# A change to a kernel

A Trainium2 kernel in raw Bass. Each change is traced through the code before it is run; then its result is given, and at the end why.

## The inputs

From the reference program:

~~~python
kernel_name = 'mk_xattn_ffn_d1_seqx_r4_8a6e81'
~~~

The reference program's inputs, by name, type and shape:

~~~text
x: float32 [16, 256, 256]
ctx_768: float32 [16, 77, 192]
L0_xattn_Wq: float32 [256, 512]
L0_xattn_Wk: float32 [192, 512]
L0_xattn_Wv: float32 [192, 512]
L0_xattn_Wo: float32 [512, 256]
L0_xattn_bo: float32 [256]
L0_ffn_wqkv: float32 [2, 256, 1536]
L0_ffn_q_scale: float32 [2, 64]
L0_ffn_k_scale: float32 [2, 64]
L0_ffn_wo: float32 [2, 512, 256]
L0_ffn_ln_g: float32 [2, 256]
L0_ffn_ln_b: float32 [2, 256]
L0_ffn_w1: float32 [2, 256, 1364]
L0_ffn_b1: float32 [2, 1364]
L0_ffn_w2: float32 [2, 682, 256]
L0_ffn_b2: float32 [2, 256]
~~~

## The kernel

This version passes the check below. Parts that the changes do not touch are left out, as marked.

~~~python
from contextlib import ExitStack
import numpy as np
import concourse.bass as bass
from concourse import mybir
F32 = mybir.dt.float32
F32R = mybir.dt.float32r
ALU = mybir.AluOpType
ACT = mybir.ActivationFunctionType
AX = mybir.AxisListType
P = 128
SEQS, T, D = 16, 256, 256
NT = T // P
KC = D // P
HEADS, DH = 8, 64
INNER = HEADS * DH
IC = INNER // P
CTX, CD = 77, 192
LAYERS = 2
ITEMS = LAYERS * SEQS
HID = int(D * 4 * 2 / 3)
FC = -(-HID // P)
TAIL = HID - (FC - 1) * P
TAIL_G = 64
W1C = 2 * (FC - 1) + 1
QKV = 3 * INNER
EPS = 1e-5
# ... lines 27 to 29 left out
MASKED = -1e30
FAR = 3e38
# ... lines 32 to 39 stand in the diff
    base = (half + 0.4 * DH) / (1.4 * DH)
    power = (np.arange(T, dtype=np.float32) - T // 2) / float(WINDOW // 2)
    scale = (base[None, :] ** power[:, None]).astype(np.float32)
    cos, sin = np.cos(freq.astype(np.float32)), np.sin(freq.astype(np.float32))
    q = scale * np.float32(QK_SCALE)
# ... lines 45 to 54 left out
    return np.eye(P, dtype=np.float32)
def at(n, per, k):
    if isinstance(n, int):
        return n * per + k
    i, c = n
    return i * (2 * per) + (c * per + k)
def of_parity(n):
    return 16 * (n // 2 + 1) if isinstance(n, int) else n[0] * 16 + 16 * (n[1] // 2 + 1)
def plus(n, d):
    return n + d if isinstance(n, int) else (n[0], n[1] + d)
def index(n):
    return n if isinstance(n, int) else n[0] * 2 + n[1]
def later(n):
    return not (isinstance(n, int) and n == 0)
def build(nc, x, ctx_in, xwq, xwk, xwv, xwo, xbo, wqkv, qsc, ksc, wo, lng, lnb, w1, b1, w2, b2, rope, mask, ident, out):
    ctx = ExitStack()
    with ctx:
        def sb(name, shape, dt=F32, where=ctx):
            return where.enter_context(nc.sbuf_tensor(name, shape, dt))
        def sem(name):
            return ctx.enter_context(nc.semaphore(name))
        y_dram = nc.dram_tensor("y_state", (SEQS, P, NT, D), F32, kind="Internal").ap()
        x1_dram = nc.dram_tensor("x1_state", (SEQS, P, NT, D), F32, kind="Internal").ap()
        pb = ctx.enter_context(nc.psum_tensor("pb", [P, 8, 512], F32))
        ones_at = sb("ones_at", [P, P])
        id_f = ones_at[:]
        mask_t = sb("mask_t", [P, 2, P])
        half_neg = sb("half_neg", [P, 2 * HEADS])
        eps_t = sb("eps_t", [P, NT])
        cos_t = sb("cos_t", [P, LAYERS, NT, 2, DH])
        sin_t = sb("sin_t", [P, LAYERS, NT, 2, DH])
# ... lines 86 to 89 left out
        wqkv_hi = sb("wqkv_hi", [P, KC, QKV], F32R)
        wqkv_lo = sb("wqkv_lo", [P, KC, QKV], F32R)
        wo_hi = sb("wo_hi", [P, IC, D], F32R)
        wo_lo = sb("wo_lo", [P, IC, D], F32R)
        w1_hi = sb("w1_hi", [P, KC, W1C, P], F32R)
        w1_lo = sb("w1_lo", [P, KC, W1C, P], F32R)
        w2_hi = sb("w2_hi", [P, FC, D], F32R)
# ... lines 97 to 102 stand in the diff
        x_mv = sb("x_mv", [P, 2, NT, 2])
        x_ve = sb("x_ve", [P, 2, NT])
        x_rs = sb("x_rs", [P, 2, NT])
        X = ExitStack()
        rope_raw = sb("rope_raw", [P, 2, NT, 2, DH], where=X)
        bo_t = sb("bo_t", [P, D], where=X)
# ... lines 109 to 124 stand in the diff
        x_nm = sb("x_nm", [P, XUNITS, 4], where=X)
        x_sum = sb("x_sum", [P, XUNITS, 4], where=X)
        x_inv = sb("x_inv", [P, XUNITS, 4], where=X)
        xo_hi = sb("xo_hi", [P, IC, D], F32R, X)
        xo_lo = sb("xo_lo", [P, IC, D], F32R, X)
# ... lines 130 to 135 stand in the diff
        r_sin = sb("r_sin", [P, NT, 2 * INNER], where=L)
        n_sq = sb("n_sq", [P, NT, 2 * HEADS], where=L)
        n_cl = sb("n_cl", [P, NT, 2 * HEADS], where=L)
        n_inv = sb("n_inv", [P, NT, 2 * HEADS], where=L)
        qk_t = sb("qk_t", [P, 2, IC, T], where=L)
# ... lines 141 to 161 left out
        qk_sq = sb("qk_sq", [P, 2 * INNER], where=L)
        x_cur = sb("x_cur", [P, NT, D], where=L)
        x_res = sb("x_res", [P, NT, D], where=L)
        x_orig = sb("x_orig", [P, NT, D], where=L)
        xt_hi = sb("xt_hi", [P, 2 * T + 1], F32R, L)
# ... lines 167 to 183 stand in the diff
        x_ptr, x_ptc, x_av = sem("x_ptr"), sem("x_ptc"), sem("x_av")
        x_ohi, x_olo, x_wo = sem("x_ohi"), sem("x_olo"), sem("x_wo")
        x_res1, y_bst, y_bmv, y_eps, y_rst, y_norm = [sem(n) for n in (
            "x_res1", "y_bst", "y_bmv", "y_eps", "y_rst", "y_norm")]
        x1_store, y_store = sem("x1_store"), sem("y_store")
        tail_w, tail_load = sem("tail_w"), sem("tail_load")
# ... lines 190 to 201 left out
        dve_bst, dve_bmv, pool_eps, pool_rst, dve_h = [sem(n) for n in ("dve_bst", "dve_bmv", "pool_eps", "pool_rst", "dve_h")]
        pe_ht, act_h, dve_hhi, dve_hlo = sem("pe_ht"), sem("act_h"), sem("dve_hhi"), sem("dve_hlo")
        pe_w1, act_gelu, dve_hg, dve_hghi, pool_hglo = [sem(n) for n in ("pe_w1", "act_gelu", "dve_hg", "dve_hghi", "pool_hglo")]
        pe_w2, dve_x2 = sem("pe_w2"), sem("dve_x2")
        CONSTS = 0
        x_rows = x.rearrange("s (t p) d -> s p t d", p=P)
# ... lines 208 to 221 stand in the diff
            b = None if whole and not 1 <= g <= SEQS else plus(g, -1)
            d = None if whole and g < 2 else plus(g, -2)
            return a, b, d, (g if whole else g[1]) % 2
        def l_iterations(eng, run, between):
            for layer in range(LAYERS):
# ... lines 227 to 247 left out
        S_BANK = [3, 4, 3, 4, 3, 4]
        PT_BANK = [5, 7, 5, 7, 5, 2]
        QT_BANK = [5, 4, 1, 2]
# ... lines 251 to 260 left out
        block = ctx.enter_context(nc.Block())
        @block.sync
        def _(sp):
            nonlocal CONSTS
# ... lines 265 to 284 stand in the diff
            ]
            for layer in range(LAYERS):
# ... lines 287 to 296 left out
            CONSTS = 16 * len(consts)
            def load_b(layer):
                sp.dma_start(raw_b[:, 0:IC * D].rearrange("p (c n) -> p c n", c=IC),
                             wo[layer].rearrange("(c p) n -> p c n", p=P)).then_inc(raw_b_in, 16)
                sp.dma_start(raw_b[:, IC * D:(IC + FC) * D].rearrange("p (c n) -> p c n", c=FC),
                             w2[layer].rearrange("(c p) n -> p c n", p=P)).then_inc(raw_b_in, 16)
            def load_qkv(layer):
                sp.dma_start(raw_a[:].rearrange("p (c n) -> p c n", c=KC),
                             wqkv[layer].rearrange("(c p) n -> p c n", p=P)).then_inc(raw_a_in, 16)
# ... lines 306 to 344 stand in the diff
                sp.wait_ge(w_lo, WEIGHT["w20" if layer == 0 else "w21"])
                sp.dma_start(w2_hi[rest, FC - 1].bitcast(F32), w2_lo[rest, FC - 1].bitcast(F32)).then_inc(tail_w, 16)
# ... lines 347 to 359 left out
            def run_l(g, layer=None):
                a, b, c, d, par = l_roles(g)
                if has_next(a):
                    sp.wait_ge(pe_xt, at(a, 1, 1))
                    sp.dma_start(x_cur[:], one(y_dram, seq_of(plus(a, 1), layer))).then_inc(cur_load, 16)
# ... lines 365 to 371 stand in the diff
                    if b is not None:
                        sp.dma_start(x_res[:], one(y_dram, seq_of(b, layer))).then_inc(res_load, 16)
                    if layer_of(c, layer) == LAYERS - 1:
                        if later(plus(c, -SEQS)):
                            sp.wait_ge(pool_x1b, at(plus(c, -1), 1, 1))
                        sp.dma_start(x_orig[:], one(x1_dram, seq_of(c, layer))).then_inc(orig_load, 16)
                if d is not None:
# ... lines 379 to 381 left out
                    dst = out_rows if layer_of(d, layer) == LAYERS - 1 else y_dram
# ... lines 383 to 391 left out
        def _(pe):
            def bank(b):
                return pb[:, b]
            def split_product(dst, pairs):
                for n, (s_hi, s_lo, m_hi, m_lo) in enumerate(pairs):
                    for k, (s, m) in enumerate(((s_hi, m_hi), (s_hi, m_lo), (s_lo, m_hi))):
                        mm = pe.matmul(dst, s, m, start=(n == 0 and k == 0),
                                       stop=(n == len(pairs) - 1 and k == 2))
                return mm
            def turn_x(n):
                pe.wait_ge(cur_load, at(n, 16, 16))
                for c in range(KC):
                    for t in range(NT):
# ... lines 405 to 432 stand in the diff
                pe.wait_ge(x_pn, at(b, XUNITS, u + 1))
                if u >= 2:
                    pe.wait_ge(x_ptc, at(b, XUNITS, u - 1))
                for k in range(4):
                    mm = pe.transpose(pb[0:CTX, u % 2, k * P:k * P + P], x_p[:, u, k, :], id_f)
                mm.then_inc(x_ptr, 1)
            def x_values(b, par, t):
# ... lines 440 to 442 left out
                for k in range(4):
                    for odd in range(2):
                        h = 2 * k + odd
                        r, col = odd * DH, (k % 2) * T + t * P
                        mm = pe.matmul(pb[r:r + DH, 6 + k // 2, col:col + P], x_v[0:CTX, par, h * DH:h * DH + DH],
                                       x_pt[0:CTX, 2 * t + odd, k, :], start=True, stop=True)
                mm.then_inc(x_av, 1)
            def x_out(a, d):
                if isinstance(d, int) and d == 0:
# ... lines 452 to 459 stand in the diff
                                       [(xo_hi_t[:, c, rows], xo_lo_t[:, c, rows], xo_hi[:, c], xo_lo[:, c])
                                        for c in range(IC)])
                mm.then_inc(x_wo, 1)
            def x_queries(a):
                pe.wait_ge(x_thi, at(a, 1, 1))
                pe.wait_ge(x_tlo, at(a, 1, 1))
                for c in range(IC):
                    cols = slice(c * P, c * P + P)
                    mm = split_product(pb[:, 4 + c // 2, (c % 2) * T:(c % 2) * T + T],
                                       [(xq_hi[:, k, cols], xq_lo[:, k, cols], xn_hi[:, k], xn_lo[:, k])
# ... lines 470 to 492 stand in the diff
                if isinstance(g, int) and g == SEQS + 1:
                    turn_x(0)
                if d is not None:
                    x_out(a, d)
                if a is not None:
                    x_queries(a)
                if b is not None:
                    x_scores(b, was, 1)
                    x_probs(b, 0)
# ... lines 502 to 520 stand in the diff
                if (t, part) == (0, 1):
                    pe.wait_ge(act_xhi, at(a, 1, 1))
# ... lines 523 to 535 left out
                cols = slice(part * INNER, part * INNER + INNER)
                mm = split_product(bank(b), [(xt_hi[:, c * T + t * P:c * T + t * P + P],
# ... lines 538 to 540 left out
            def turn_h(b, c):
# ... lines 542 to 544 left out
                for k in range(KC):
                    for t in range(NT):
                        mm = pe.transpose(pb[:, 3, k * T + t * P:k * T + t * P + P], h_n[:, t, k * P:k * P + P], id_f)
# ... lines 548 to 669 left out
            def run_l(g, layer=None):
# ... lines 671 to 732 left out
                    turn_qk(a, b, c, 3)
                if b is not None:
# ... lines 735 to 741 stand in the diff
        @block.scalar
# ... lines 743 to 772 stand in the diff
                    act.wait_ge(x_ptr, at(plus(b, -1), XUNITS, u + 1))
                for k in range(4):
                    e = nc.scalar.activation(x_p[:, u, k, :], pb[:, 2 + u % 2, k * P:k * P + CTX], ACT.Exp,
                                             bias=x_nm[:, u, k:k + 1], scale=1.0, accum_out=x_sum[:, u, k:k + 1])
                e.then_inc(x_exp, 1)
            def x_probs_copy(b, u):
                act.wait_ge(x_ptr, at(b, XUNITS, u + 1))
                nc.scalar.activation(x_pt[0:CTX, u].rearrange("p k n -> p (k n)"), pb[0:CTX, u % 2],
                                     ACT.Copy).then_inc(x_ptc, 1)
            def run_x(g):
# ... lines 783 to 809 stand in the diff
                    x_probs_copy(b, 2)
                    x_probs_copy(b, 3)
                    act.wait_ge(x_av, at(b, NT, NT))
                    for k in range(2):
                        nc.scalar.activation(xo_hi_t[:, 2 * k:2 * k + 2].rearrange("p c t -> p (c t)"), pb[:, 6 + k],
# ... lines 815 to 825 stand in the diff
                nc.scalar.activation(dst, pb[:, 3].rearrange("p (c t) -> p c t", c=KC), ACT.Copy).then_inc(act_xhi, 1)
            def square(a, t, part):
# ... lines 828 to 875 left out
            def copy_qk(a, k):
                act.wait_ge(pe_qkt, at(a, 4, k + 1))
                nc.scalar.activation(qk_t[:, k // 2, 2 * (k % 2):2 * (k % 2) + 2].rearrange("p c t -> p (c t)"),
                                     pb[:, QT_BANK[k]], ACT.Copy).then_inc(act_qkt, 1)
            def next_weights(g, m):
# ... lines 881 to 887 stand in the diff
                                             raw_a[:].rearrange("p (c n) -> p c n", c=KC)[:, :, cols], ACT.Copy)
                    if m == 2:
                        e.then_inc(w_hi, 1)
                if g == SEQS + 1 and m == 0:
                    act.wait_ge(raw_b_in, 64)
# ... lines 893 to 950 left out
            def between(g):
# ... lines 952 to 958 stand in the diff
        @block.vector
        def _(dve):
            def split_lo(name, src, hi, lo):
                dve.wait_ge(w_hi, WEIGHT[name])
                nc.vector.tensor_tensor(lo, src, hi.bitcast(F32), ALU.subtract).then_inc(w_lo, 1)
# ... lines 964 to 988 left out
            def x_turned_lo(a):
                dve.wait_ge(x_thi, at(a, 1, 1))
                nc.vector.tensor_tensor(xn_lo[:].rearrange("p c t -> p (c t)"), pb[:, 0],
                                        xn_hi[:].rearrange("p c t -> p (c t)").bitcast(F32),
                                        ALU.subtract).then_inc(x_tlo, 1)
            def x_maxes(b, u):
                dve.wait_ge(x_s, at(b, XUNITS, u + 1))
                nc.vector.tensor_reduce(x_nm[:, u], pb[:, 2 + u % 2].rearrange("p (k n) -> p k n", k=4)[:, :, 0:CTX],
                                        AX.X, ALU.max, negate=True).then_inc(x_max, 1)
            def x_norm_probs(b, u):
                dve.wait_ge(x_exp, at(b, XUNITS, u + 1))
                nc.vector.reciprocal(x_inv[:, u], x_sum[:, u]).then_inc(x_rec, 1)
# ... lines 1001 to 1016 stand in the diff
                    x_norm_probs(b, 0)
# ... lines 1018 to 1037 left out
                if d is not None:
# ... lines 1039 to 1042 left out
                    for t in range(NT):
                        e = nc.vector.tensor_scalar(y_x[:, t], x1_x[:, t], x_mv[:, 1, t, 0:1], x_rs[:, 1, t:t + 1],
                                                    ALU.subtract, ALU.mult)
                    e.then_inc(y_norm, 1)
                if b is not None:
                    x_norm_probs(b, 2)
                if ahead:
# ... lines 1050 to 1060 stand in the diff
                        hi = xo_hi_t[:, 2 * k:2 * k + 2].rearrange("p c t -> p (c t)")
                        nc.vector.tensor_tensor(xo_lo_t[:, 2 * k:2 * k + 2].rearrange("p c t -> p (c t)"), pb[:, 6 + k],
# ... lines 1063 to 1080 stand in the diff
                if later(c):
                    dve.wait_ge(pool_x1b, at(plus(c, -1), 1, 1))
# ... lines 1083 to 1174 left out
            def run_l(g, layer=None):
# ... lines 1176 to 1252 left out
                if isinstance(g, int) and g == SEQS - 1:
                    split_lo("qkv1", raw_a[:].rearrange("p (c n) -> p c n", c=KC), wqkv_hi[:], wqkv_lo[:])
                if isinstance(g, int) and g == SEQS + 2:
                    split_lo("w21", raw_b[:, IC * D:].rearrange("p (c n) -> p c n", c=FC), w2_hi[:], w2_lo[:])
            def between(g):
# ... lines 1258 to 1272 stand in the diff
                pool.wait_ge(s_eps, at(n, 1, 1))
                nc.gpsimd.tensor_tensor(out, eps_out, half_neg[:, 0:NT], ALU.pow).then_inc(s_out, 1)
            def x_bias_rows(a, par):
                pool.wait_ge(x_load[par], of_parity(a))
                nc.gpsimd.tensor_tensor(x_b[:, par], x_in[:, par], bo_t[:].unsqueeze(1).broadcast_to([P, NT, D]),
                                        ALU.add).then_inc(x_bias, 1)
            def run_x(g):
                a, b, d, par = x_roles(g)
# ... lines 1281 to 1297 stand in the diff
                pool.wait_ge(dve_cl, at(a, NT, t + 1))
                nc.gpsimd.tensor_tensor(n_inv[:, t], n_cl[:, t], half_neg[:], ALU.pow).then_inc(pool_inv, 1)
# ... lines 1300 to 1345 left out
def kernel(x, ctx_768, L0_xattn_Wq, L0_xattn_Wk, L0_xattn_Wv, L0_xattn_Wo, L0_xattn_bo, L0_ffn_wqkv, L0_ffn_q_scale,
# ... lines 1347 to 1349 left out
    def rows_padded(w, rows):
        w = np.asarray(w)
        p = np.zeros(w.shape[:-2] + (rows,) + w.shape[-1:], w.dtype)
        p[..., :w.shape[-2], :] = w
        return p
# ... lines 1355 to 1358 left out
    for m in range(FC):
        n = P if m < FC - 1 else TAIL
        for part in range(2):
            src = slice(part * HID + m * P, part * HID + m * P + n)
            chunk, to = (2 * m + part, 0) if m < FC - 1 else (W1C - 1, part * TAIL_G)
            w1_p[:, :, chunk, to:to + n] = w1[:, :, src]
            b1_p[:, to:to + n, part, m] = b1[:, src]
    w2 = rows_padded(L0_ffn_w2, FC * P)
    tail = w2[:, HID - TAIL:HID]
    w2[:, HID:HID + TAIL] = tail
    w2[:, HID + TAIL + 1:HID + 2 * TAIL + 1] = tail
# ... lines 1370 to 1378 stand in the diff
        "w1": w1_p.reshape(LAYERS, D, W1C * P), "b1": b1_p,
        "w2": w2, "b2": np.asarray(L0_ffn_b2)[0],
# ... lines 1381 to 1391 left out
~~~

## The check

Each version is built for the chip and then run in the instruction-level simulator with its race detector on. The run must end, and the outputs must be finite and agree with the reference within bounds. A version can fail by a data race, a semaphore race, a deadlock, NaN or inf, wrong values, a read of memory that it has not written, or a refusal by the build. The simulator fills memory that was never written with NaN and refuses most reads of bytes that still belong to an earlier tile. The race detector takes semaphore waits and drains, with what follows from them, as order. Queue order serves between TensorE's matmuls and transposes, except in the row-tile case below; on another engine it does not order a compute instruction's write after an earlier compute instruction's read, whatever the distance. It also counts as data races, when nothing orders them, two engines on one PSUM bank and 32-partition quadrant, reads included; two matmuls from different row tiles of one tiling mode into one bank and quadrant; and two Pool instructions in which different Q7 cores both read or both write the same 16 partitions, the cores being counted from each operand's start partition. A wait on an engine's compute instruction covers its earlier compute instructions. Most reads of SBUF or PSUM bytes last written under another tensor's name are refused, padding included.

## Change 1, to the kernel above

~~~diff
--- before.py
+++ after.py
@@ -32,8 +32,11 @@
 UNITS = 6
 XUNITS = 4
 SHIFT_PIECES = [(0, 112), (112, 15)]
+GROUP = 4
+GROUPS = SEQS // GROUP
+GCTX = GROUP * CTX
 WEIGHT = {name: n + 1 for n, name in enumerate(
-    ["xq", "xo", "wo0", "w20", "qkv0", "w10", "qkv1", "wo1", "w11", "w21"])}
+    ["xq", "xk", "xv", "xo", "wo0", "w20", "q0", "k0", "v0", "w10a", "w10b", "w10c", "qkv1", "wo1", "w11", "w21"])}
 def rope_tables():
     half = np.arange(0, DH, 2, dtype=np.float32)
     freq = np.arange(T, dtype=np.float32)[:, None] * (1.0 / 10000.0 ** (half / DH))[None, :]
@@ -97,6 +100,8 @@
         w2_lo = sb("w2_lo", [P, FC, D], F32R)
         raw_a = sb("raw_a", [P, KC * QKV])
         raw_b = sb("raw_b", [P, (IC + FC) * D])
+        xk_raw = raw_a[:, 2 * KC * INNER:3 * KC * INNER].rearrange("p (c n) -> p c n", c=2)
+        xv_raw = raw_b[:, 0:2 * INNER].rearrange("p (c n) -> p c n", c=2)
         x2 = sb("x2", [P, 2, NT, D])
         x1_x, y_x = x2[:, 0], x2[:, 1]
         x_st = sb("x_st", [P, 2, NT, 6])
@@ -109,16 +114,12 @@
         sc_t = sb("sc_t", [P, LAYERS, 2, 2, DH], where=X)
         xq_hi = sb("xq_hi", [P, KC, INNER], F32R, X)
         xq_lo = sb("xq_lo", [P, KC, INNER], F32R, X)
-        xk_w = sb("xk_w", [P, 2, INNER], where=X)
-        xv_w = sb("xv_w", [P, 2, INNER], where=X)
         x_in = sb("x_in", [P, 2, NT, D], where=X)
-        c_in = sb("c_in", [P, 2, D], where=X)
         xn = sb("xn", [P, NT, D], where=X)
         xn_hi = sb("xn_hi", [P, KC, T], F32R, X)
         xn_lo = sb("xn_lo", [P, KC, T], F32R, X)
-        c_t = sb("c_t", [P, 2, CTX], where=X)
         xq_t = sb("xq_t", [P, 2, IC, T], where=X)
-        xk_t = sb("xk_t", [P, 2, IC, CTX], where=X)
+        xk_t = sb("xk_t", [P, 2, IC, GCTX], where=X)
         x_v = sb("x_v", [P, 2, INNER], where=X)
         x_p = sb("x_p", [P, XUNITS, 4, CTX], where=X)
         x_pt = sb("x_pt", [P, XUNITS, 4, P], where=X)
@@ -130,6 +131,13 @@
         xo_hi_t = sb("xo_hi_t", [P, IC, T], F32R, X)
         xo_lo_t = sb("xo_lo_t", [P, IC, T], F32R, X)
         x_b = sb("x_b", [P, 2, NT, D], where=X)
+        xk_hi = sb("xk_hi", [P, 2, INNER], F32R, X)
+        xk_lo = sb("xk_lo", [P, 2, INNER], F32R, X)
+        xv_hi = sb("xv_hi", [P, 2, INNER], F32R, X)
+        xv_lo = sb("xv_lo", [P, 2, INNER], F32R, X)
+        c_hi = sb("c_hi", [P, 2, 2, GCTX], F32R, X)
+        c_lo = sb("c_lo", [P, 2, GCTX], F32R, X)
+        c_raw = sb("c_raw", [P, 2, GCTX], where=X)
         X.close()
         L = ctx.enter_context(ExitStack())
         r_cos = sb("r_cos", [P, NT, 2 * INNER], where=L)
@@ -167,17 +175,18 @@
         xt_lo = sb("xt_lo", [P, 2 * T + 1], F32R, L)
         id_in, const_in = sem("id_in"), sem("const_in")
         raw_a_in, raw_b_in = sem("raw_a_in"), sem("raw_b_in")
+        xq_in, xk_in, xv_in, bo_in = sem("xq_in"), sem("xk_in"), sem("xv_in"), sem("bo_in")
         w_hi, w_lo = sem("w_hi"), sem("w_lo")
         const_made = sem("const_made")
         zero_made = sem("zero_made")
-        x_load, c_load = [sem(f"x_load{u}") for u in range(2)], [sem(f"c_load{u}") for u in range(2)]
+        x_load, c_load = [sem(f"x_load{u}") for u in range(2)], sem("c_load")
         x_bst, x_bmv = sem("x_bst"), sem("x_bmv")
         x_eps, x_rst = sem("x_eps"), sem("x_rst")
         x_norm = sem("x_norm")
         x_bias = sem("x_bias")
-        x_tr, c_tr = sem("x_tr"), sem("c_tr")
+        x_tr = sem("x_tr")
         x_thi, x_tlo = sem("x_thi"), sem("x_tlo")
-        c_cp = sem("c_cp")
+        c_rounded, c_rest = sem("c_rounded"), sem("c_rest")
         x_pq, x_pk, x_pv = sem("x_pq"), sem("x_pk"), sem("x_pv")
         x_cq, x_ck, x_cv = sem("x_cq"), sem("x_ck"), sem("x_cv")
         x_s, x_max, x_exp, x_rec, x_pn = sem("x_s"), sem("x_max"), sem("x_exp"), sem("x_rec"), sem("x_pn")
@@ -208,14 +217,11 @@
         out_rows = out.rearrange("s (t p) d -> s p t d", p=P)
         def one(t, n):
             return t[bass.ds(n, 1)].rearrange("o p t d -> p (o t) d")
-        def x_iterations(eng, run):
-            for g in range(3):
+        def x_iterations(run):
+            for g in range(SEQS + 2):
                 run(g)
-            with eng.Fori(1, SEQS // 2 - 1) as i:
-                for u in range(2):
-                    run((i, u + 1))
-            for g in range(SEQS - 1, SEQS + 2):
-                run(g)
+        def next_keys(a):
+            return ((a - 1) // GROUP + 1, (a - 1) % GROUP) if a is not None and 1 <= a <= SEQS - GROUP else None
         def x_roles(g):
             whole = isinstance(g, int)
             a = None if whole and g >= SEQS else g
@@ -265,20 +271,24 @@
             def load_x(n):
                 par = (n if isinstance(n, int) else n[1]) % 2
                 sp.dma_start(x_in[:, par], one(x_rows, index(n))).then_inc(x_load[par], 16)
-                sp.dma_start(c_in[0:CTX, par, 0:CD],
-                             ctx_in[bass.ds(index(n), 1)].rearrange("o s d -> s (o d)")).then_inc(c_load[par], 16)
-            sp.wait_ge(zero_made, 1)
+            def load_c(group):
+                if group:
+                    sp.wait_ge(c_rest, group)
+                sp.dma_start(c_raw[:], ctx_in[:, :, group * GCTX:(group + 1) * GCTX].rearrange("c p n -> p c n")).then_inc(c_load, 16)
+            def load_kv(w, to, done):
+                sp.dma_start(to, w.rearrange("(c p) n -> p c n", p=P)).then_inc(done, 16)
             load_x(0)
             sp.dma_start(ones_at[:], ident).then_inc(id_in, 16)
             sp.dma_start(raw_a[:, 0:KC * INNER].rearrange("p (c n) -> p c n", c=KC),
-                         xwq.rearrange("(c p) n -> p c n", p=P)).then_inc(raw_a_in, 16)
+                         xwq.rearrange("(c p) n -> p c n", p=P)).then_inc(xq_in, 16)
+            load_kv(xwk, xk_raw, xk_in)
+            load_c(0)
+            load_kv(xwv, xv_raw, xv_in)
+            load_x(1)
+            sp.dma_start(bo_t[:], xbo.partition_broadcast(P)).then_inc(bo_in, 16)
             sp.dma_start(raw_a[:, KC * INNER:KC * INNER + IC * D].rearrange("p (c n) -> p c n", c=IC),
                          xwo.rearrange("(c p) n -> p c n", p=P)).then_inc(raw_a_in, 16)
-            load_x(1)
             consts = [
-                (xk_w[:], xwk.rearrange("(c p) n -> p c n", p=P)),
-                (xv_w[:], xwv.rearrange("(c p) n -> p c n", p=P)),
-                (bo_t[:], xbo.partition_broadcast(P)),
                 (mask_t[:], mask),
                 (rope_raw[:], rope),
                 (b2_t[:], b2.partition_broadcast(P)),
@@ -306,39 +316,40 @@
             def load_w1(layer):
                 sp.dma_start(raw_a[:, 0:KC * W1C * P].rearrange("p (c n) -> p c n", c=KC),
                              w1[layer].rearrange("(c p) n -> p c n", p=P)).then_inc(raw_a_in, 16)
-            load_b(0)
             def run_x(g):
                 a, b, d, par = x_roles(g)
+                if g == 0:
+                    load_c(1)
+                    sp.wait_ge(w_lo, WEIGHT["xv"])
+                    load_b(0)
+                if g in (GROUP, 2 * GROUP):
+                    load_c(g // GROUP + 1)
                 if d is not None:
-                    sp.wait_ge(x_res1, at(d, 1, 1))
-                    sp.dma_start(one(x1_dram, index(d)), x1_x).then_inc(x1_store, 16)
-                    sp.wait_ge(y_norm, at(d, 1, 1))
-                    sp.dma_start(one(y_dram, index(d)), y_x).then_inc(y_store, 16)
-                if not isinstance(g, int) or g < SEQS - 2:
-                    sp.wait_ge(x_norm, at(a, 1, 1))
-                    sp.wait_ge(x_bias, at(a, 1, 1))
-                    sp.wait_ge(c_tr, at(a, 1, 1))
-                    load_x(plus(a, 2))
-                if isinstance(g, int) and g == 0:
+                    sp.wait_ge(x_res1, d + 1)
+                    sp.dma_start(one(x1_dram, d), x1_x).then_inc(x1_store, 16)
+                    sp.wait_ge(y_norm, d + 1)
+                    sp.dma_start(one(y_dram, d), y_x).then_inc(y_store, 16)
+                if g < SEQS - 2:
+                    sp.wait_ge(x_norm, a + 1)
+                    sp.wait_ge(x_bias, a + 1)
+                    load_x(a + 2)
+                if g == 0:
                     sp.wait_ge(w_lo, WEIGHT["xo"])
                     load_qkv(0)
-                if isinstance(g, int) and g == 1:
-                    sp.wait_ge(w_lo, WEIGHT["qkv0"])
+                if g == 4:
+                    sp.wait_ge(w_lo, WEIGHT["w20"])
+                    load_b(1)
+                if g == 6:
+                    sp.wait_ge(w_lo, WEIGHT["v0"])
                     load_w1(0)
-                    load_b(1)
-                if isinstance(g, int) and g == SEQS - 1:
+                if g == SEQS - 1:
                     sp.wait_ge(y_store, 16 * (SEQS - 2))
+                    sp.wait_ge(x_pv, SEQS)
                     sp.dma_start(x_cur[:], one(y_dram, 0)).then_inc(cur_load, 16)
                     sp.dma_start(x_res[:], one(y_dram, 0)).then_inc(res_load, 16)
-                    sp.wait_ge(w_lo, WEIGHT["w10"])
+                    sp.wait_ge(w_lo, WEIGHT["w10c"])
                     load_qkv(1)
-            for g in range(3):
-                run_x(g)
-            with sp.Fori(1, SEQS // 2 - 2) as i:
-                for u in range(2):
-                    run_x((i, u + 1))
-            for g in range(SEQS - 3, SEQS + 2):
-                run_x(g)
+            x_iterations(run_x)
             second, third = slice(TAIL, 2 * TAIL), slice(2 * TAIL + 1, 3 * TAIL + 1)
             rest = slice(TAIL, 2 * TAIL + 1)
             def tail_weights(layer):
@@ -365,7 +376,7 @@
                 if isinstance(d, int) and d == SEQS:
                     tail_weights(1)
                 if isinstance(g, int) and g == 2:
-                    sp.wait_ge(zero_made, 2)
+                    sp.wait_ge(zero_made, 1)
                 if c is not None:
                     sp.wait_ge(dve_x1, at(c, 1, 1))
                     shift_down(c)
@@ -405,28 +416,24 @@
                         mm = pe.transpose(pb[:, 3, c * T + t * P:c * T + t * P + P], x_cur[:, t, c * P:c * P + P], id_f)
                 mm.then_inc(pe_xt, 1)
             pe.wait_ge(id_in, 16)
-            def x_turn(a, par):
+            def x_turn(a):
                 pe.wait_ge(x_norm, at(a, 1, 1))
                 for c in range(KC):
                     for t in range(NT):
                         mm = pe.transpose(pb[:, 0, c * T + t * P:c * T + t * P + P], xn[:, t, c * P:c * P + P], id_f)
                 mm.then_inc(x_tr, 1)
-                pe.wait_ge(c_load[par], of_parity(a))
-                for c in range(2):
-                    mm = pe.transpose(pb[:, 1, c * P:c * P + CTX], c_in[0:CTX, par, c * P:c * P + P],
-                                      id_f[0:CTX, 0:CTX])
-                mm.then_inc(c_tr, 1)
             def x_scores(b, par, t):
                 if t == 0:
                     pe.wait_ge(x_cq, at(b, 2, 2))
-                    pe.wait_ge(x_ck, at(b, 1, 1))
+                    pe.wait_ge(x_ck, IC * (b // GROUP + 1))
                 else:
                     pe.wait_ge(x_exp, at(b, XUNITS, 2))
                 for k in range(4):
                     for odd in range(2):
                         r = odd * DH
                         mm = pe.matmul(pb[:, 2 + odd, k * P:k * P + CTX], xq_t[r:r + DH, par, k, t * P:t * P + P],
-                                       xk_t[r:r + DH, par, k, :], start=True, stop=True)
+                                       xk_t[r:r + DH, b // GROUP % 2, k, b % GROUP * CTX:(b % GROUP + 1) * CTX],
+                                       start=True, stop=True)
                         if k == 3:
                             mm.then_inc(x_s, 1)
             def x_probs(b, u):
@@ -452,8 +459,6 @@
                     pe.wait_ge(w_lo, WEIGHT["xo"])
                 pe.wait_ge(x_ohi, at(d, 2, 2))
                 pe.wait_ge(x_olo, at(d, 2, 2))
-                if a is not None:
-                    pe.wait_ge(c_cp, at(a, 1, 1))
                 for t in range(NT):
                     rows = slice(t * P, t * P + P)
                     mm = split_product(pb[:, 1, t * D:t * D + D],
@@ -470,23 +475,29 @@
                                         for k in range(KC)])
                     if c % 2:
                         mm.then_inc(x_pq, 1)
-            def x_keys_values(a):
-                if isinstance(a, int) and a == 0:
-                    pe.wait_ge(const_in, CONSTS)
-                pe.wait_ge(c_cp, at(a, 1, 1))
-                for c in range(IC):
-                    for k in range(2):
-                        mm = pe.matmul(pb[:, 6, c * P:c * P + CTX], xk_w[:, k, c * P:c * P + P], c_t[:, k, :],
-                                       start=(k == 0), stop=(k == 1))
-                mm.then_inc(x_pk, 1)
-                for k in range(2):
-                    mm = pe.matmul(pb[0:CTX, 7, :], c_t[:, k, :], xv_w[:, k, :], start=(k == 0), stop=(k == 1))
-                mm.then_inc(x_pv, 1)
+            def over_context(dst, pairs):
+                for k, (s, m) in enumerate(pairs):
+                    mm = pe.matmul(dst, s, m, start=(k == 0), stop=(k == 4))
+                return mm
+            def x_keys(group, c, b):
+                pe.wait_ge(c_rest, group + 1)
+                u, cols = group % 2, slice(c * P, c * P + P)
+                over_context(pb[:, b, 0:GCTX], [(xk_hi[:, 0, cols], c_hi[:, u, 0]), (xk_hi[:, 0, cols], c_lo[:, u]),
+                                                (xk_lo[:, 0, cols], c_hi[:, u, 0]), (xk_hi[:, 1, cols], c_hi[:, u, 1]),
+                                                (xk_lo[0:DH, 1, cols], c_hi[0:DH, u, 1])]).then_inc(x_pk, 1)
+            def x_values_of(a):
+                if a == 0:
+                    pe.wait_ge(w_lo, WEIGHT["xv"])
+                u, cols = a // GROUP % 2, slice(a % GROUP * CTX, (a % GROUP + 1) * CTX)
+                over_context(pb[0:CTX, 7, :], [(c_hi[:, u, 0, cols], xv_hi[:, 0]), (c_hi[:, u, 0, cols], xv_lo[:, 0]),
+                                               (c_lo[:, u, cols], xv_hi[:, 0]), (c_hi[:, u, 1, cols], xv_hi[:, 1]),
+                                               (c_hi[0:DH, u, 1, cols], xv_lo[0:DH, 1])]).then_inc(x_pv, 1)
+            FIRST_KEYS = [2, 3, 1, 6]
             def run_x(g):
                 a, b, d, par = x_roles(g)
                 was = 1 - par
                 if isinstance(g, int) and g == 0:
-                    x_turn(0, 0)
+                    x_turn(0)
                     pe.wait_ge(w_lo, WEIGHT["xq"])
                 if b is not None:
                     x_scores(b, was, 0)
@@ -502,19 +513,26 @@
                     if d is not None:
                         pe.wait_ge(x_res1, at(d, 1, 1))
                     x_probs(b, 1)
-                if a is not None:
-                    x_keys_values(a)
+                if a == 0:
+                    pe.wait_ge(w_lo, WEIGHT["xk"])
+                    for c in range(IC):
+                        x_keys(0, c, FIRST_KEYS[c])
+                if next_keys(a):
+                    x_keys(*next_keys(a), 6)
+                if a is not None:
+                    x_values_of(a)
                 if b is not None:
                     x_probs(b, 2)
                     x_probs(b, 3)
+                    if next_keys(a):
+                        pe.wait_ge(x_ck, IC + a)
                     if a is not None:
-                        pe.wait_ge(x_ck, at(a, 1, 1))
                         pe.wait_ge(x_cv, at(a, 1, 1))
                     for t in range(NT):
                         x_values(b, was, t)
                 if a is not None and not (isinstance(a, int) and a == SEQS - 1):
-                    x_turn(plus(a, 1), 1 - par)
-            x_iterations(pe, run_x)
+                    x_turn(plus(a, 1))
+            x_iterations(run_x)
             QKV_BANK = {(0, 0): 0, (0, 1): 1, (0, 2): 2, (1, 0): 0, (1, 1): 1, (1, 2): 2}
             def project(a, d, t, part):
                 b = QKV_BANK[t, part]
@@ -735,7 +753,8 @@
                     out_product(b, 1)
             def between(g):
                 if g == 0:
-                    pe.wait_ge(w_lo, WEIGHT["w10"])
+                    pe.wait_ge(w_lo, WEIGHT["w10c"])
+                    pe.wait_ge(zero_made, 1)
                 elif g == SEQS:
                     pe.wait_ge(w_lo, WEIGHT["qkv1"])
             l_iterations(pe, run_l, between)
@@ -743,30 +762,32 @@
         def _(act):
             def split_hi(name, src, dst):
                 nc.scalar.activation(dst, src, ACT.Copy).then_inc(w_hi, 1)
-            act.wait_ge(raw_a_in, 32)
-            split_hi("xq", raw_a[:, 0:KC * INNER].rearrange("p (c n) -> p c n", c=KC), xq_hi[:])
-            split_hi("xo", raw_a[:, KC * INNER:KC * INNER + IC * D].rearrange("p (c n) -> p c n", c=IC), xo_hi[:])
-            def split_third(g, m):
-                if not isinstance(g, int) or not 1 <= g <= 2:
-                    return
-                if g == 1:
+            def layer_weights(g):
+                if g == 2:
+                    act.wait_ge(raw_b_in, 32)
+                    split_hi("wo0", raw_b[:, 0:IC * D].rearrange("p (c n) -> p c n", c=IC), wo_hi[:])
+                if g == 3:
+                    split_hi("w20", raw_b[:, IC * D:].rearrange("p (c n) -> p c n", c=FC), w2_hi[:])
+                if 4 <= g < 7:
+                    act.wait_ge(raw_a_in, 32)
+                    cols = slice((g - 4) * INNER, (g - 3) * INNER)
+                    split_hi("qkv"[g - 4] + "0", raw_a[:].rearrange("p (c n) -> p c n", c=KC)[:, :, cols], wqkv_hi[:, :, cols])
+                if 8 <= g < 11:
                     act.wait_ge(raw_a_in, 48)
-                    cols = slice(m * INNER, m * INNER + INNER)
-                    e = nc.scalar.activation(wqkv_hi[:, :, cols], raw_a[:].rearrange("p (c n) -> p c n", c=KC)[:, :, cols],
-                                             ACT.Copy)
-                else:
-                    act.wait_ge(raw_a_in, 64)
-                    chunks = slice(m * 4, min(m * 4 + 4, W1C))
-                    e = nc.scalar.activation(w1_hi[:, :, chunks], raw_a[:, 0:KC * W1C * P].rearrange(
-                        "p (c m n) -> p c m n", c=KC, n=P)[:, :, chunks], ACT.Copy)
-                if m == 2:
-                    e.then_inc(w_hi, 1)
+                    chunks = slice((g - 8) * 4, min((g - 7) * 4, W1C))
+                    split_hi("w10" + "abc"[g - 8], raw_a[:, 0:KC * W1C * P].rearrange(
+                        "p (c m n) -> p c m n", c=KC, n=P)[:, :, chunks], w1_hi[:, :, chunks])
+            def c_round(group):
+                act.wait_ge(c_load, 16 * (group + 1))
+                if group >= 2:
+                    act.wait_ge(x_pv, GROUP * (group - 1))
+                nc.scalar.activation(c_hi[:, group % 2], c_raw[:], ACT.Copy).then_inc(c_rounded, 1)
             def x_turned(a):
                 act.wait_ge(x_tr, at(a, 1, 1))
                 nc.scalar.activation(xn_hi[:].rearrange("p c t -> p (c t)"), pb[:, 0], ACT.Copy).then_inc(x_thi, 1)
-                act.wait_ge(c_tr, at(a, 1, 1))
-                nc.scalar.activation(c_t[:], pb[:, 1, 0:2 * P].rearrange("p (c n) -> p c n", c=2)[:, :, 0:CTX],
-                                     ACT.Copy).then_inc(c_cp, 1)
+            def copy_keys(group, c, b):
+                act.wait_ge(x_pk, IC * group + c + 1)
+                nc.scalar.activation(xk_t[:, group % 2, c], pb[:, b, 0:GCTX], ACT.Copy).then_inc(x_ck, 1)
             def x_exps(b, u):
                 act.wait_ge(x_max, at(b, XUNITS, u + 1))
                 if later(b):
@@ -783,27 +804,33 @@
                 a, b, d, par = x_roles(g)
                 if isinstance(g, int) and g == 0:
                     x_turned(0)
+                    act.wait_ge(xq_in, 16)
+                    split_hi("xq", raw_a[:, 0:KC * INNER].rearrange("p (c n) -> p c n", c=KC), xq_hi[:])
+                    act.wait_ge(xk_in, 16)
+                    split_hi("xk", xk_raw, xk_hi[:])
+                    c_round(0)
+                    act.wait_ge(xv_in, 16)
+                    split_hi("xv", xv_raw, xv_hi[:])
                 if b is not None:
                     x_exps(b, 0)
                     x_exps(b, 1)
-                split_third(g, 0)
                 if a is not None:
                     for k in range(2):
                         act.wait_ge(x_pq, at(a, 2, k + 1))
                         nc.scalar.activation(xq_t[:, par, 2 * k:2 * k + 2].rearrange("p c t -> p (c t)"), pb[:, 4 + k],
                                              ACT.Copy, scale=DH ** -0.5).then_inc(x_cq, 1)
-                split_third(g, 1)
+                layer_weights(g)
                 if b is not None:
                     x_exps(b, 2)
                     x_probs_copy(b, 0)
-                split_third(g, 2)
-                if b is not None:
                     x_exps(b, 3)
                     x_probs_copy(b, 1)
-                if a is not None:
-                    act.wait_ge(x_pk, at(a, 1, 1))
-                    nc.scalar.activation(xk_t[:, par], pb[:, 6].rearrange("p (c n) -> p c n", c=IC)[:, :, 0:CTX],
-                                         ACT.Copy).then_inc(x_ck, 1)
+                if a == 0:
+                    for c in range(IC):
+                        copy_keys(0, c, (2, 3, 1, 6)[c])
+                if next_keys(a):
+                    copy_keys(*next_keys(a), 6)
+                if a is not None:
                     act.wait_ge(x_pv, at(a, 1, 1))
                     nc.scalar.activation(x_v[0:CTX, par], pb[0:CTX, 7], ACT.Copy).then_inc(x_cv, 1)
                 if b is not None:
@@ -815,11 +842,13 @@
                                              ACT.Copy).then_inc(x_ohi, 1)
                 if a is not None and not (isinstance(a, int) and a == SEQS - 1):
                     x_turned(plus(a, 1))
-                if isinstance(g, int) and g == 0:
-                    act.wait_ge(raw_b_in, 32)
-                    split_hi("wo0", raw_b[:, 0:IC * D].rearrange("p (c n) -> p c n", c=IC), wo_hi[:])
-                    split_hi("w20", raw_b[:, IC * D:].rearrange("p (c n) -> p c n", c=FC), w2_hi[:])
-            x_iterations(act, run_x)
+                if g == 0:
+                    act.wait_ge(raw_a_in, 16)
+                    split_hi("xo", raw_a[:, KC * INNER:KC * INNER + IC * D].rearrange("p (c n) -> p c n", c=IC), xo_hi[:])
+                    c_round(1)
+                if g in (GROUP, 2 * GROUP):
+                    c_round(g // GROUP + 1)
+            x_iterations(run_x)
             def x_hi(n):
                 act.wait_ge(pe_xt, at(n, 1, 1))
                 dst = shifted(xt_hi)
@@ -881,7 +910,7 @@
                 if not isinstance(g, int):
                     return
                 if g == SEQS - 1 and m < 3:
-                    act.wait_ge(raw_a_in, 80)
+                    act.wait_ge(raw_a_in, 64)
                     act.wait_ge(pe_qkv, 6 * SEQS)
                     cols = slice(m * INNER, m * INNER + INNER)
                     e = nc.scalar.activation(wqkv_hi[:, :, cols],
@@ -952,7 +981,7 @@
                 if g == 0:
                     x_hi(0)
                 elif g == SEQS + 2:
-                    act.wait_ge(raw_a_in, 96)
+                    act.wait_ge(raw_a_in, 80)
                     act.wait_ge(pe_w1, FC * SEQS)
                     split_hi("w11", raw_a[:, 0:KC * W1C * P].rearrange("p (c m n) -> p c m n", c=KC, n=P), w1_hi[:])
             l_iterations(act, run_l, between)
@@ -1001,16 +1030,45 @@
                 dve.wait_ge(x_rec, at(b, XUNITS, u + 1))
                 nc.vector.tensor_tensor(x_p[:, u], x_p[:, u], x_inv[:, u].unsqueeze(2).broadcast_to([P, 4, CTX]),
                                         ALU.mult).then_inc(x_pn, 1)
+            def layer_weights(g):
+                if g == 2:
+                    split_lo("wo0", raw_b[:, 0:IC * D].rearrange("p (c n) -> p c n", c=IC), wo_hi[:], wo_lo[:])
+                if g == 3:
+                    split_lo("w20", raw_b[:, IC * D:].rearrange("p (c n) -> p c n", c=FC), w2_hi[:], w2_lo[:])
+                if 4 <= g < 7:
+                    cols = slice((g - 4) * INNER, (g - 3) * INNER)
+                    split_lo("qkv"[g - 4] + "0", raw_a[:].rearrange("p (c n) -> p c n", c=KC)[:, :, cols],
+                             wqkv_hi[:, :, cols], wqkv_lo[:, :, cols])
+                if 8 <= g < 11:
+                    chunks = slice((g - 8) * 4, min((g - 7) * 4, W1C))
+                    split_lo("w10" + "abc"[g - 8], raw_a[:, 0:KC * W1C * P].rearrange(
+                        "p (c m n) -> p c m n", c=KC, n=P)[:, :, chunks], w1_hi[:, :, chunks], w1_lo[:, :, chunks])
+                if g == 12:
+                    dve.wait_ge(const_in, CONSTS)
+                    for layer in range(LAYERS):
+                        for j, tab in enumerate((cos_t, sin_t)):
+                            nc.vector.tensor_tensor(
+                                tab[:, layer].rearrange("p t j d -> p t (j d)"),
+                                rope_raw[:, j].rearrange("p t j d -> p t (j d)"),
+                                sc_t[:, layer, j].rearrange("p j d -> p (j d)").unsqueeze(1).broadcast_to([P, NT, 2 * DH]),
+                                ALU.mult).then_inc(const_made, 1)
+            def c_rests(group):
+                u = group % 2
+                dve.wait_ge(c_rounded, group + 1)
+                nc.vector.tensor_tensor(c_lo[:, u], c_raw[:, 0], c_hi[:, u, 0].bitcast(F32), ALU.subtract)
+                nc.vector.tensor_tensor(c_hi[DH:P, u, 1], c_raw[DH:P, 1], c_hi[DH:P, u, 1].bitcast(F32),
+                                        ALU.subtract).then_inc(c_rest, 1)
             def run_x(g):
                 a, b, d, par = x_roles(g)
                 ahead = a is not None and not (isinstance(a, int) and a == SEQS - 1)
-                if isinstance(g, int) and g == 0:
+                if g == 0:
                     x_stats(0, 0)
                     x_normed(0, 0)
+                    x_turned_lo(0)
                     split_lo("xq", raw_a[:, 0:KC * INNER].rearrange("p (c n) -> p c n", c=KC), xq_hi[:], xq_lo[:])
-                    x_turned_lo(0)
-                    split_lo("xo", raw_a[:, KC * INNER:KC * INNER + IC * D].rearrange("p (c n) -> p c n", c=IC), xo_hi[:],
-                             xo_lo[:])
+                    split_lo("xk", xk_raw, xk_hi[:], xk_lo[:])
+                    c_rests(0)
+                    split_lo("xv", xv_raw, xv_hi[:], xv_lo[:])
                 if b is not None:
                     x_maxes(b, 0)
                     x_maxes(b, 1)
@@ -1050,11 +1108,7 @@
                     x_normed(plus(a, 1), 1 - par)
                 if b is not None:
                     x_norm_probs(b, 3)
-                if isinstance(g, int) and g == 1:
-                    split_lo("qkv0", raw_a[:].rearrange("p (c n) -> p c n", c=KC), wqkv_hi[:], wqkv_lo[:])
-                if isinstance(g, int) and g == 2:
-                    split_lo("w10", raw_a[:, 0:KC * W1C * P].rearrange("p (c m n) -> p c (m n)", c=KC, n=P),
-                             w1_hi[:].rearrange("p c m n -> p c (m n)"), w1_lo[:].rearrange("p c m n -> p c (m n)"))
+                layer_weights(g)
                 if b is not None:
                     for k in range(2):
                         dve.wait_ge(x_ohi, at(b, 2, k + 1))
@@ -1063,18 +1117,13 @@
                                                 hi.bitcast(F32), ALU.subtract).then_inc(x_olo, 1)
                 if ahead:
                     x_turned_lo(plus(a, 1))
-                if isinstance(g, int) and g == 0:
-                    dve.wait_ge(const_in, CONSTS)
-                    for layer in range(LAYERS):
-                        for j, tab in enumerate((cos_t, sin_t)):
-                            nc.vector.tensor_tensor(
-                                tab[:, layer].rearrange("p t j d -> p t (j d)"),
-                                rope_raw[:, j].rearrange("p t j d -> p t (j d)"),
-                                sc_t[:, layer, j].rearrange("p j d -> p (j d)").unsqueeze(1).broadcast_to([P, NT, 2 * DH]),
-                                ALU.mult).then_inc(const_made, 1)
-                    split_lo("wo0", raw_b[:, 0:IC * D].rearrange("p (c n) -> p c n", c=IC), wo_hi[:], wo_lo[:])
-                    split_lo("w20", raw_b[:, IC * D:].rearrange("p (c n) -> p c n", c=FC), w2_hi[:], w2_lo[:])
-            x_iterations(dve, run_x)
+                if g == 0:
+                    split_lo("xo", raw_a[:, KC * INNER:KC * INNER + IC * D].rearrange("p (c n) -> p c n", c=IC), xo_hi[:],
+                             xo_lo[:])
+                    c_rests(1)
+                if g in (GROUP, 2 * GROUP):
+                    c_rests(g // GROUP + 1)
+            x_iterations(run_x)
             def residual(c):
                 dve.wait_ge(pe_wo, at(c, 1, 1))
                 dve.wait_ge(res_load, at(c, 16, 16))
@@ -1258,15 +1307,12 @@
                 if g == 0:
                     dve.wait_ge(const_made, 2 * LAYERS)
                 elif g == 2:
-                    dve.wait_ge(zero_made, 2)
+                    dve.wait_ge(zero_made, 1)
             l_iterations(dve, run_l, between)
         @block.gpsimd
         def _(pool):
             nc.gpsimd.memset(half_neg[:], -0.5)
             nc.gpsimd.memset(eps_t[:], EPS)
-            nc.gpsimd.memset(xt_hi[:, T:T + 1].bitcast(F32), 0.0)
-            nc.gpsimd.memset(xt_lo[:, T:T + 1].bitcast(F32), 0.0)
-            nc.gpsimd.memset(c_in[:], 0.0).then_inc(zero_made, 1)
             def deviation(var, eps_out, out, n, s_in, s_in_v, s_eps, s_out):
                 pool.wait_ge(s_in, s_in_v)
                 nc.gpsimd.tensor_tensor(eps_out, var, eps_t[:], ALU.add).then_inc(s_eps, 1)
@@ -1281,17 +1327,21 @@
                 ahead = a is not None and not (isinstance(a, int) and a == SEQS - 1)
                 if isinstance(g, int) and g == 0:
                     deviation(x_mv[:, 0, :, 1], x_ve[:, 0], x_rs[:, 0], 0, x_bmv, 1, x_eps, x_rst)
-                    pool.wait_ge(const_in, CONSTS)
-                    x_bias_rows(0, 0)
-                    x_bias_rows(1, 1)
                 if d is not None:
                     deviation(x_mv[:, 1, :, 1], x_ve[:, 1], x_rs[:, 1], d, y_bmv, at(d, 1, 1), y_eps, y_rst)
                 if ahead:
                     n = plus(a, 1)
                     deviation(x_mv[:, 0, :, 1], x_ve[:, 0], x_rs[:, 0], n, x_bmv, at(n, 1, 1), x_eps, x_rst)
+                if g == 0:
+                    pool.wait_ge(bo_in, 16)
+                    x_bias_rows(0, 0)
+                    x_bias_rows(1, 1)
                 if d is not None and not (isinstance(d, int) and d >= SEQS - 2):
                     x_bias_rows(plus(d, 2), par)
-            x_iterations(pool, run_x)
+            x_iterations(run_x)
+            pool.wait_ge(x_pv, SEQS)
+            nc.gpsimd.memset(xt_hi[:, T:T + 1].bitcast(F32), 0.0)
+            nc.gpsimd.memset(xt_lo[:, T:T + 1].bitcast(F32), 0.0)
             nc.gpsimd.memset(x1[:, 0, 1], 0.0)
             nc.gpsimd.memset(hg_hi[:, FC - 1].bitcast(F32), 1.0).then_inc(zero_made, 1)
             def inverse_norms(a, t):
@@ -1370,9 +1420,13 @@
     for row in (HID + TAIL, HID + 2 * TAIL + 1):
         w2[LAYERS - 1, row] = np.asarray(L0_ffn_b2)[LAYERS - 1]
     by_channel = lambda v: np.ascontiguousarray(np.asarray(v).reshape(LAYERS, KC, P).transpose(0, 2, 1))
+    def last_rows_twice(w):
+        w = np.asarray(w)
+        return np.concatenate([w, w[P:]])
+    ctx = last_rows_twice(np.asarray(ctx_768).transpose(2, 0, 1).reshape(CD, SEQS * CTX)).reshape(2, P, SEQS * CTX)
     arrays = {
-        "x": np.asarray(x), "ctx": np.asarray(ctx_768),
-        "xwq": np.asarray(L0_xattn_Wq), "xwk": rows_padded(L0_xattn_Wk, 2 * P), "xwv": rows_padded(L0_xattn_Wv, 2 * P),
+        "x": np.asarray(x), "ctx": ctx,
+        "xwq": np.asarray(L0_xattn_Wq), "xwk": last_rows_twice(L0_xattn_Wk), "xwv": last_rows_twice(L0_xattn_Wv),
         "xwo": np.asarray(L0_xattn_Wo), "xbo": np.asarray(L0_xattn_bo),
         "wqkv": np.asarray(L0_ffn_wqkv), "qsc": np.asarray(L0_ffn_q_scale), "ksc": np.asarray(L0_ffn_k_scale),
         "wo": np.asarray(L0_ffn_wo), "lng": by_channel(L0_ffn_ln_g), "lnb": by_channel(L0_ffn_ln_b),
~~~

### Trace

1. Hunks in order.
- Constants: GROUP=4, GROUPS=4, GCTX=308; WEIGHT renumbered xq1 xk2 xv3 xo4 wo0 5 w20 6 q0 7 k0 8 v0 9 w10a-c 10-12 qkv1 13 and on.
- Buffers: xk_raw in raw_a columns 2048:3072, xv_raw in raw_b 0:1024; xk_w, xv_w, c_in, c_t go; xk_t grows; xk/xv/c hi and lo and c_raw appear at the end of X.
- Semaphores: xq_in, xk_in, xv_in, bo_in, c_rounded, c_rest new; c_load single; c_tr, c_cp gone.
- `x_iterations` is now a plain loop; `next_keys` added.
- SP: `sp.wait_ge(zero_made, 1)` removed, load order changed, `load_c`, `load_b`, `load_w1` moved.
- PE: context transpose removed; keys in banks 2,3,1,6 then 6; values in bank 7; waits changed.
- ACT and DVE: weight splits spread over g=2..10; `c_round`, `c_rests`, `copy_keys`; constants at g=12; raw_a_in counts.
- Pool: three memsets and the first `zero_made` increment go; xt memsets move behind `x_pv`; bias rows follow both deviations.
- Host: `last_rows_twice`, transposed context.

2. Context shapes. (192,1232) plus its last 64 rows gives 256 rows, reshaped (2,128,1232). Chunk 1 therefore holds rows 128..191 twice. `c_rests` replaces c_hi[64:128,u,1] by the remainder. Full-K chunk 1 gives hi·hi + hi·lo, and the 0:DH product adds lo·hi. Chunk 0 has its three terms, so five matmuls, stop at k==4. The sums are right. The in-place subtract uses matching elements and both SBUF inputs start at partition 64, the same quadrant.

3. Do the matmuls with K=64 conflict with those of K=128 in one bank? The 64-row ones all start at row 0, and the 128-row mode has a single tile, so no two row tiles of one mode meet. M=77 is used as a stationary width in F32R; the Trainium skill does not say of a limit, and N is 308 or 512, within 512. A small doubt stays.

4. Weight counts. ACT increments w_hi in the order xq, xk, xv, xo (g=0), wo0 (2), w20 (3), q,k,v (4-6), w10a-c (8-10). DVE follows the same order, and each WEIGHT value matches. raw_a_in: xo 16, qkv0 32, w1 48, qkv1 64, w11 80, against ACT waits of 16, 32, 48, 64, 80. raw_b_in: 32 then 64. `load_b(0)` waits for xv at 3, `load_b(1)` for w20, `load_w1(0)` for v0; each reader is behind the wait. Closed.

5. c_raw and c_hi reuse. `load_c(1)` waits c_rest 1, which follows c_rounded 1. `c_round(2)` at g=4 waits c_load 48 and x_pv 4, so values a=0..3 have read slot 0. `c_round(3)` at g=8 waits x_pv 8, so a=4..7 have read slot 1. `c_rests` is behind c_rounded. Closed.

6. Keys. a=1 gives group 1 chunk 0, x_pk 5, x_ck 5=IC+1. a=5 gives (2,0), x_ck 9. a=12 gives (3,3), x_ck 16. Scores for b=4 at g=5 wait 8, b=12 at g=13 wait 16. xk_t[0] is rewritten from a=5, and its last reader is b=3 at g=4, ahead of the matmul whose x_pk ACT waits for. Closed.

7. PSUM. Banks 2,3,1,6 at g=0 are released by x_ck 4, waited before scores at g=1. Bank 6 at g=2 onward is released by x_ohi and x_olo in `x_out`; `x_values` waits IC+a. Bank 7 at g=1: x_values_of(1) needs the copy for a=0 done. `x_queries(1)` waits x_thi 2, and ACT issues that after x_cv 1, so it is covered. Bank 1 without c_cp: its probability copies precede x_ohi on ACT. Closed.

8. X and L overlap. X through x_b sums to 79488 bytes, and xk_hi to c_raw reach 105728; old X sums to 82952. SP and Pool both wait `x_pv` at 16, after every matmul that reads xk, xv or c. The xt zeros are waited by PE through `zero_made` 1. DVE and SP also wait 1. Closed.

9. Deadlock at g=0? ACT goes x_turned(0), xq, xk, c_round(0), xv. DVE goes x_turned_lo, xq, xk, c_rests(0), xv. PE waits xq, xk, xv in that order. SP waits c_rest 1, xv, x_norm, x_bias 1. Pool's bias comes after deviation(1), which needs x_load[1], already issued. c_round(1) needs `load_c(1)`, issued at the head of SP's g=0. No cycle.

10. Waits that went with the removed Pool memset. Before, Pool ran `memset(half_neg)`, `memset(eps_t)`, the xt memsets and `memset(c_in[:], 0.0).then_inc(zero_made, 1)`. SP waited `zero_made` 1 before `load_x(0)`. DVE's statistics wait for x_load, and Pool's first `deviation` waits `x_bmv` 1. That chain put the memsets' completion before Pool's own first read of eps_t.

11. What orders it now? Pool issues `nc.gpsimd.memset(eps_t[:], EPS)` with no increment, then `pool.wait_ge(s_in, s_in_v)` on x_bmv 1, then `tensor_tensor(eps_out, var, eps_t[:], ALU.add)`. x_bmv comes from DVE after `load_x(0)`, and SP issues that load with no wait on Pool. `zero_made` is first raised after the whole X phase. So no semaphore or drain covers the memset before the read.

12. Does queue order serve? The check names it for TensorE only. The kernel treats Pool the same way: it waits `s_eps` between the add and the pow on the same queue, and DVE waits `x_rec` between reciprocal and multiply. The Trainium skill's GPSIMD page says completion gates only what waits on the semaphore, though its stale-read case concerns different cores, and here each core reads its own partitions. By the check's terms the eps_t write and read remain unordered. half_neg is saved: the pow waits `s_eps` from the add, which covers the earlier memset.

13. Other same-engine places: bias rows wait bo_in and x_load; `c_rests` has two writes to disjoint bytes; the cos and sin tables are covered by const_made. Nothing more is open.

14. Weighing. Groups, banks, counts and aliasing close. One fault remains, present on every schedule and met at the first Pool arithmetic: eps_t is written by a memset and read by the next Pool instruction with its ordering chain through `zero_made` removed. The forecast is a data race on eps_t. The doubts are whether the detector accepts Pool queue order for a read after a write, and the F32R width of 77.

Verdict before the run: it fails with a data race (chance of passing: 30 in 100).

### Result

The version failed with a data race.

~~~text
RaceCondition: Single-core race (core 0)
READ(eps_t) without proper synchronization with prior op WRITE(eps_t) which is Pool instruction #6, but this READ is only synchronized with Pool instructions through #4.
Prior Instruction I-15413 :  PL Memset out=[dt.float32@eps_t_set:[[2, 128], [1, 2]]] mode=Const constant=925353388 
Current Instruction I-15415 :  PL TensorTensor wait:S[x_bmv]>=1 out=[dt.float32@x_ve_set:[[4, 128], [1, 2]]] in=[dt.float32@x_mv_set+1:[[8, 128], [2, 2]], dt.float32@eps_t_set:[[2, 128], [1, 2]]] op=AluOpType.add  update:S[x_eps]++1
~~~

## Trying a fix

Steps 10 to 12 found this fault. READ(eps_t) is I-15415, waiting only on x_bmv; WRITE(eps_t) is Memset I-15413, Pool instruction #6, with Pool covered through #4. The memset needs a counted completion ahead of the add. A semaphore of its own leaves the zero_made counts alone and covers half_neg too.

~~~diff
--- before.py
+++ after.py
@@ -180,4 +180,5 @@
         const_made = sem("const_made")
         zero_made = sem("zero_made")
+        eps_made = sem("eps_made")
         x_load, c_load = [sem(f"x_load{u}") for u in range(2)], sem("c_load")
         x_bst, x_bmv = sem("x_bst"), sem("x_bmv")
@@ -1313,5 +1314,6 @@
         def _(pool):
             nc.gpsimd.memset(half_neg[:], -0.5)
-            nc.gpsimd.memset(eps_t[:], EPS)
+            nc.gpsimd.memset(eps_t[:], EPS).then_inc(eps_made, 1)
+            pool.wait_ge(eps_made, 1)
             def deviation(var, eps_out, out, n, s_in, s_in_v, s_eps, s_out):
                 pool.wait_ge(s_in, s_in_v)
~~~

Pool now waits for the completion of the eps_t memset before its first add, and that wait also covers the earlier half_neg memset. The increment depends on nothing, so no cycle can form, and SP still starts its loads freely. One more semaphore is taken. The larger risk is a second fault that the early stop hid, in the aliasing of the X tail or the five F32R products of the context. Chance of passing: 80 in 100.

The patched version passed the check.

The pass confirms that the missing order on `eps_t` was the one fault the check found; it was not run on a chip. The patch cures it with true completion order and keeps the change whole, giving up one semaphore and a Pool wait. Counting the memset on `zero_made` should also serve, with Pool waiting for 1 on it before the add and the printed waits on that semaphore raised to 2; that form was not run.

## Why change 1 failed

The check's rule decides the case: semaphore waits and drains, with what follows from them, order accesses, and queue order serves between TensorE's matmuls and transposes, except in the row-tile case, not for this read after a write on Pool.

Before the change, `memset(c_in[:], 0.0).then_inc(zero_made, 1)` covered the earlier memsets, those of half_neg and eps_t among them, and SP's wait before `load_x(0)` carried that order on to `x_bmv`.

A chip would probably not be harmed. Both operands start at partition 0, so each Q7 core reads what it wrote itself, and the GPSIMD page says a core starts the next instruction after finishing its share; its stale read needs a different core. The read also comes after an HBM load and DVE work. Not run on a chip.

The trace in hindsight. The forecast was right, and by the real cause: steps 10 and 11 traced the lost `zero_made` chain. Step 3 is too wide: `x_scores` also runs 64-row matmuls, and those with `odd` 1 start at row 64 and write bank 3, where `x_keys(0, 1, 3)` has written from row 0. What keeps those two row tiles apart is the `x_ck` 4 wait that step 7 names, not a common start row. Step 8's sums of 79488, 105728 and 82952 bytes and step 6's `x_ck` values 5, 9 and 16 hold. The result answers step 12's question, the first doubt of step 14: the detector does not take Pool queue order for this read after a write. The patched version, which keeps the 77-column F32R operand, settles step 3's doubt for the build and simulator only. The trace named no second fault, and the patched version's pass showed none.

To carry over. When a change removes or moves a semaphore increment or a wait on it, list the instructions on the incrementing engine, earlier ones included, which the increment covered. Then find what now orders each later access that conflicts with theirs, the same engine's own included.
